# A change to a kernel

A Trainium2 kernel in raw Bass for eight cores. Each change is traced through the code before it is run; then its result is given, and at the end why.

## The inputs

From the reference program:

~~~python
kernel_name = 'mk_sandwich_d1_jaxref_2048_d97cb2'
~~~

The reference program's inputs, by name, type and shape, before any split over the cores:

~~~text
L0_attn_x: float32 [2, 8192, 2048]
L0_attn_q_a_w: float32 [2048, 1536]
L0_attn_q_a_ln_w: float32 [1536]
L0_attn_q_b_w: float32 [1536, 3072]
L0_attn_kv_a_w: float32 [2048, 576]
L0_attn_kv_a_ln_w: float32 [512]
L0_attn_kv_b_w: float32 [512, 4096]
L0_attn_o_w: float32 [2048, 2048]
L0_ffn_SU_ug: float32 [2048]
L0_ffn_SU_dp: float32 [8192]
L0_ffn_Wscale_ug: float32 [16384]
L0_ffn_Wscale_dp: float32 [2048]
L0_ffn_W_up: float32 [8192, 2048]
L0_ffn_W_gate: float32 [8192, 2048]
L0_ffn_W_down: float32 [2048, 8192]
~~~

## The kernel

This version passes the check below. Parts that the changes do not touch are left out, as marked.

~~~python
import contextlib
import math
import numpy as np
import ml_dtypes
import concourse.bass as bass
import concourse.mybir as mybir
from concourse.bass_utils import run_bass_kernel_spmd
F32 = mybir.dt.float32
BF16 = mybir.dt.bfloat16
AF = mybir.ActivationFunctionType
ALU = mybir.AluOpType
AX = mybir.AxisListType
D = 2048
# ... lines 14 to 19 left out
INTER = 8192
# ... lines 21 to 25 left out
NC_ = 8
T = 8192
OWN = T // 4
NT = OWN // 128
NKT = T // 128
NCH = OWN // 512
LIMS = [16 * (s + 1) for s in range(NCH)]
ENGINES = 5
def build_program():
    nc = bass.Bass("TRN2", target_bir_lowering=False)
    def din(name, shape, dt):
        return nc.dram_tensor(name, shape, dt, kind="ExternalInput")
    x_own = din("x_own", [OWN, D], F32)
    x_batch = din("x_batch", [T, D], F32)
    q_a_w = din("q_a_w", [D, QL], F32)
    q_b_w = din("q_b_w", [QL, H * QK], F32)
# ... lines 42 to 56 stand in the diff
    sin16_own = din("sin16_own", [OWN, 512], F32)
    h128 = din("h128", [128, 128], F32)
# ... lines 59 to 62 left out
    fconst = din("fconst", [128, 4], F32)
    out = nc.dram_tensor("out", [OWN, D], F32, kind="ExternalOutput")
# ... lines 65 to 79 stand in the diff
            return ar.ap().bitcast(BF16)[:, 2 * off:2 * off + n]
        onesb = sbuf("onesb", [128, 128], BF16)
        identb = sbuf("identb", [128, 128], BF16)
        identf = sbuf("identf", [128, 128], F32)
        h128f = sbuf("h128f", [128, 128], F32)
        hsu_sb = sbuf("hsu_sb", [128, 16 * 128], BF16)
        h128b_sb = sbuf("h128b_sb", [128, 128], BF16)
        colscr = sbuf("colscr", [128, 256], F32)
# ... lines 88 to 94 stand in the diff
        bnst = sbuf("bnst", [128, 24], F32)
        mvt = sbuf("mvt", [128, 2], F32)
        rstdt = sbuf("rstdt", [128, 4], F32)
        sstat = sbuf("sstat", [128, 16], F32)
        fc = sbuf("fc", [128, 4], F32)
# ... lines 100 to 104 left out
        g1 = ctx.enter_context(nc.psum_tensor("g1", [128, 1024], F32))
        g2 = ctx.enter_context(nc.psum_tensor("g2", [128, 1024], F32))
        g3 = ctx.enter_context(nc.psum_tensor("g3", [128, 512], F32))
        g4 = ctx.enter_context(nc.psum_tensor("g4", [128, 512], F32))
        g5 = ctx.enter_context(nc.psum_tensor("g5", [128, 512], F32))
        g6 = ctx.enter_context(nc.psum_tensor("g6", [128, 512], F32))
        psA = g3.ap().bitcast(BF16)
        psB = g4.ap().bitcast(BF16)
# ... lines 113 to 115 left out
        def stage_end(e, n):
            e.drain().then_inc(s_stage, 1)
            e.wait_ge(s_stage, ENGINES * n)
# ... lines 119 to 123 left out
        def bn_stats4(e, src, done):
            for j in range(4):
                e.bn_stats(out=bnst[:, j * 6:(j + 1) * 6], in_=src[:, j * 512:(j + 1) * 512])
            e.drain()
            e.bn_aggr(out=mvt[:, 0:2], in_=bnst[:, :]).then_inc(done, 1)
        def ln_rstd(e, done):
            e.activation(out=rstdt[:, 0:1], in_=mvt[:, 1:2], func=AF.Ln, bias=fc[:, 0:1])
            e.drain()
            e.activation(out=rstdt[:, 1:2], in_=rstdt[:, 0:1], func=AF.Exp,
                         scale=-0.5).then_inc(done, 1)
        def evict16(e, dst, done):
            e.copy(out=dst[:, 0:1024], in_=psA[:, :])
            e.drain()
            e.copy(out=dst[:, 1024:2048], in_=psB[:, :]).then_inc(done, 1)
        s_const = sem("s_const")
        s_folded = sem("s_folded")
        N_CONST = 12
# ... lines 141 to 147 stand in the diff
            e.dma_start(out=colscr[:, 0:64], in_=su_dp_cols.ap()).then_inc(s_const, 16)
        def const_dve(e):
# ... lines 150 to 152 left out
            e.tensor_tensor(out=upsc_cols[:, :], in0=upsc_cols[:, :], in1=colscr[:, 0:64],
                            op=ALU.mult)
            for c in range(16):
# ... lines 156 to 162 stand in the diff
        qan_own = vbf(AR1, 12288, 12 * OWN)
        qan3 = qan_own.rearrange("p (c t) -> p c t", c=12)
# ... lines 165 to 183 left out
        def a_dve(e):
            for i in range(NT):
                xt = AR2[:, (i % 2) * 2048:(i % 2) * 2048 + 2048]
# ... lines 187 to 189 left out
                e.tensor_scalar(out=ln1tm, in0=xt, scalar1=mvt[:, 0:1], scalar2=rstdt[:, 1:2],
                                op0=ALU.subtract, op1=ALU.mult).then_inc(a_ln, 1)
# ... lines 192 to 200 left out
                e.tensor_tensor(out=sstat[:, 4:5], in0=sstat[:, 3:4], in1=sstat[:, 2:3],
                                op=ALU.add).then_inc(a_ssq, 1)
                e.wait_ge(a_qrstd, i + 1)
                e.tensor_scalar(out=ln1tm[:, 0:1536], in0=qatmp, scalar1=rstdt[:, 2:3],
                                scalar2=None, op0=ALU.mult).then_inc(a_qan, 1)
        def a_act(e):
            e.wait_ge(s_const, 16 * N_CONST)
            for i in range(NT):
# ... lines 209 to 216 left out
                e.copy(out=qatmp[:, 1024:1536], in_=ps4[:, :]).then_inc(a_tmp, 1)
                e.wait_ge(a_ssq, i + 1)
                e.activation(out=rstdt[:, 3:4], in_=sstat[:, 4:5], func=AF.Ln, scale=1.0 / QL,
                             bias=fc[:, 1:2])
                e.drain()
                e.activation(out=rstdt[:, 2:3], in_=rstdt[:, 3:4], func=AF.Exp, scale=-0.5,
                             bias=fc[:, 2:3]).then_inc(a_qrstd, 1)
# ... lines 224 to 227 left out
                e.copy(out=qan3[:, 8:12, i * 128:(i + 1) * 128],
                       in_=psB[:, 0:512].rearrange("p (c t) -> p c t", c=4)).then_inc(a_qev, 1)
# ... lines 230 to 267 left out
        def b_sync(e):
# ... lines 269 to 278 left out
            e.wait_ge(b_sp[0], 16 * (NT // 2))
            e.wait_ge(b_sp[1], 16 * (NT // 2))
        def b_pe(e):
            e.wait_ge(b_fold, 1)
            for t in range(NT):
                if t >= 2:
                    e.wait_ge(b_sp[t % 2], 16 * (t // 2))
                for half in range(2):
                    if t > 0 or half > 0:
                        e.wait_ge(b_ev, 2 * t + half)
# ... lines 289 to 297 left out
            e.transpose(g5[0:16, 0:128], colscr[:, 64:80], identf[:, :]).then_inc(b_t1, 1)
# ... lines 299 to 655 left out
        def d_dve(e):
            for u, (hp, w) in enumerate(UNITS):
# ... lines 658 to 719 left out
                for hl in range(2):
# ... lines 721 to 724 left out
                    e.tensor_tensor(out=outh[hl][:, :], in0=psO[hl][:, :], in1=bcf[hl][:, :],
                                    op=ALU.mult).then_inc(d_out[hl], 1)
# ... lines 727 to 772 left out
        def e_pe(e):
            def tail(w):
                for tau in range(2):
                    i = 2 * w + tau
                    if tau == 0:
                        e.wait_ge(e_ev, min(w + 2, NW2))
                    if i > 0:
                        e.wait_ge(e_at, i)
                    for dc in range(16):
                        t = e.transpose((g1 if dc < 8 else g2)[:, (dc % 8) * 128:(dc % 8) * 128 + 128],
                                        aofb[w % 2][:, dc * 256 + tau * 128:dc * 256 + (tau + 1) * 128],
                                        identf[:, :])
                    t.then_inc(e_tp, 1)
            e.wait_ge(e_ow, 16)
            for w in range(NW2):
# ... lines 788 to 795 left out
                for dc in range(16):
                    pst, col = psdc(dc)
# ... lines 798 to 806 left out
        def e_act(e):
            def tail(w):
                for tau in range(2):
                    i = 2 * w + tau
                    e.wait_ge(e_tp, i + 1)
                    if i >= 2:
                        e.wait_ge(e_ln, i - 1)
                    e.copy(out=atm2[tau][:, 0:1024], in_=g1[:, :])
                    e.drain()
                    e.copy(out=atm2[tau][:, 1024:2048], in_=g2[:, :]).then_inc(e_at, 1)
                    e.wait_ge(e_bn, i + 1)
                    ln_rstd(e, e_rstd)
            for w in range(NW2):
# ... lines 820 to 827 left out
                e.copy(out=a[:, 3584:4096], in_=g6[:, :]).then_inc(e_ev, 1)
# ... lines 829 to 831 left out
        def e_dve(e):
            for i in range(NT):
                w, tau = i // 2, i % 2
# ... lines 835 to 841 left out
                e.wait_ge(e_xb[w % 2], 16 * (2 * (w // 2) + tau + 1))
                n = 2 * (w // 2) + tau
                if n > 0:
                    e.wait_ge(e_st[w % 2], 16 * n)
# ... lines 846 to 897 stand in the diff
            for i in range(NT):
                if i >= 1:
                    e.wait_ge(g_ln, i)
                e.dma_start(out=xb3[:, :], in_=x2d[i * 128:(i + 1) * 128, :]).then_inc(g_x, 16)
        def g_dve(e):
            for w in range(NCH):
# ... lines 904 to 913 left out
                for st in range(4):
                    step = 1 << st
                    for c in range(16):
                        dst = nxt[c][:, :] if st < 3 else h_sb[:, c * OWN + w * 512:
# ... lines 918 to 924 left out
        def g_act(e):
            for w in range(NCH):
                for tau in range(4):
                    i = w * 4 + tau
                    e.wait_ge(g_bn, i + 1)
                    ln_rstd(e, g_rstd)
                    e.wait_ge(g_tp, i + 1)
                    if w > 0:
                        e.wait_ge(g_mm, 16 * w)
                    e.copy(out=ln3v[:, 0:8, tau * 128:(tau + 1) * 128],
                           in_=psA[:, :].rearrange("p (c t) -> p c t", c=8))
                    e.drain()
                    e.copy(out=ln3v[:, 8:16, tau * 128:(tau + 1) * 128],
                           in_=psB[:, :].rearrange("p (c t) -> p c t", c=8)).then_inc(g_fm, 1)
                if w > 0:
                    e.wait_ge(g_h, w)
                for c in range(16):
                    e.wait_ge(g_mm, 16 * w + c + 1)
                    e.copy(out=fA[c][:, :], in_=(g5, g6)[c % 2][:, :]).then_inc(g_ev, 1)
        def g_pe(e):
            for w in range(NCH):
                for tau in range(4):
                    i = w * 4 + tau
                    e.wait_ge(g_ln, i + 1)
                    if i > 0:
                        e.wait_ge(g_fm, i)
                    transposes16(e, ln3tm, identb, g_tp)
                e.wait_ge(g_fm, 4 * (w + 1))
                for c in range(16):
                    n = 16 * w + c
                    if n >= 2:
                        e.wait_ge(g_ev, n - 1)
# ... lines 957 to 1194 stand in the diff
                a_pe(e)
                stage_end(e, 1)
# ... lines 1197 to 1199 left out
                stage_end(e, 3)
                d_pe(e)
# ... lines 1202 to 1213 stand in the diff
                a_act(e)
                stage_end(e, 1)
# ... lines 1216 to 1218 left out
                stage_end(e, 3)
                d_act(e)
# ... lines 1221 to 1232 stand in the diff
                const_dve(e)
                a_dve(e)
# ... lines 1235 to 1239 left out
                d_dve(e)
# ... lines 1241 to 1251 stand in the diff
                a_pool(e)
# ... lines 1253 to 1257 left out
                d_pool(e)
# ... lines 1259 to 1269 stand in the diff
                a_sp(e)
# ... lines 1271 to 1275 left out
                d_sp(e)
# ... lines 1277 to 1288 stand in the diff
    x = np.ascontiguousarray(np.asarray(inputs["L0_attn_x"], dtype=np.float32)
                             .reshape(2 * T, D))
    q_a_w = np.ascontiguousarray(inputs["L0_attn_q_a_w"], dtype=np.float32)
    q_b_w = np.asarray(inputs["L0_attn_q_b_w"], dtype=np.float32)
# ... lines 1293 to 1301 stand in the diff
    su_dp = np.asarray(inputs["L0_ffn_SU_dp"], dtype=np.float32)
    wsc_ug = np.asarray(inputs["L0_ffn_Wscale_ug"], dtype=np.float32)
    wsc_dp = np.asarray(inputs["L0_ffn_Wscale_dp"], dtype=np.float32)
# ... lines 1305 to 1309 left out
    def hmat(m):
        Hm = np.array([[1.0]], dtype=np.float32)
# ... lines 1312 to 1317 stand in the diff
    ident_f = np.eye(128, dtype=np.float32)
    def cols(v, npart=128):
        return np.ascontiguousarray(v.reshape(-1, npart).T.astype(np.float32))
    in_maps = []
    for r in range(NC_):
# ... lines 1323 to 1339 left out
        mp = {
            "x_own": np.ascontiguousarray(xb[own_rows]),
            "x_batch": np.ascontiguousarray(xb),
# ... lines 1343 to 1352 stand in the diff
            "h128": H128m, "ones_bf": ones_b, "ident_bf": ident_b,
            "ident_f32": ident_f, "masks_in": np.ascontiguousarray(mk),
# ... lines 1355 to 1370 left out
def kernel(**inputs):
    in_maps = _host_inputs(inputs)
    nc = build_program()
    res = run_bass_kernel_spmd(nc, in_maps, core_ids=list(range(NC_)))
    shards = [res.results[r]["out"] for r in range(NC_)]
    return _assemble(shards)
~~~

## The check

Each version is built for the chip and then run in the instruction-level simulator with its race detector on. The run must end, and the outputs must be finite and agree with the reference within bounds. A version can fail by a data race, a semaphore race, a deadlock, NaN or inf, wrong values, a read of memory that it has not written, or a refusal by the build. The simulator fills memory that was never written with NaN and refuses most reads of bytes that still belong to an earlier tile. The race detector takes semaphore waits and drains, with what follows from them, as order. Queue order serves between TensorE's matmuls and transposes, except in the row-tile case below; on another engine it does not order a compute instruction's write after an earlier compute instruction's read, whatever the distance. It also counts as data races, when nothing orders them, two engines on one PSUM bank and 32-partition quadrant, reads included; two matmuls from different row tiles of one tiling mode into one bank and quadrant; and two Pool instructions in which different Q7 cores both read or both write the same 16 partitions, the cores being counted from each operand's start partition. A wait on an engine's compute instruction covers its earlier compute instructions. Most reads of SBUF or PSUM bytes last written under another tensor's name are refused, padding included.

## Change 1, to the kernel above

~~~diff
--- before.py
+++ after.py
@@ -42,15 +42,15 @@
     kv_a_w = din("kv_a_w", [D, KVL + ROPE], F32)
     kv_b_w = din("kv_b_w", [KVL, H * 256], F32)
     o_w = din("o_w", [D, D], F32)
-    w_up = din("w_up", [INTER, D], F32)
-    w_gate = din("w_gate", [INTER, D], F32)
-    w_down = din("w_down", [D, INTER], F32)
+    wug = din("wug", [2 * INTER, D], F32)
+    wdn = din("wdn", [INTER, D], F32)
     wq_cols = din("wq_cols", [128, QL // 128], F32)
     wkv_cols = din("wkv_cols", [128, KVL // 128], F32)
     su_ug_cols = din("su_ug_cols", [128, 16], F32)
     su_dp_cols = din("su_dp_cols", [128, 64], F32)
     wsc_ug_cols = din("wsc_ug_cols", [128, 128], F32)
-    wsc_dp_cols = din("wsc_dp_cols", [128, 16], F32)
+    wsc_dp_bc = din("wsc_dp_bc", [128, D], F32)
+    m64_in = din("m64_in", [128, 128], BF16)
     cos_all = din("cos_all", [T, 32], F32)
     sin_all = din("sin_all", [T, 32], F32)
     cos16_own = din("cos16_own", [OWN, 512], F32)
@@ -65,15 +65,15 @@
     qspill = nc.dram_tensor("qspill", [OWN, H * QK], BF16)
     ospill = nc.dram_tensor("ospill", [H * VD, OWN], BF16)
     x2d = nc.dram_tensor("x2d", [OWN, D], F32)
-    y2d = nc.dram_tensor("y2d", [INTER, OWN], BF16)
-    wdTd = nc.dram_tensor("wdTd", [INTER, D], BF16)
+    zd = nc.dram_tensor("zd", [INTER, OWN], BF16)
+    wdp = nc.dram_tensor("wdp", [INTER, D], BF16)
     with contextlib.ExitStack() as ctx:
         def sbuf(name, shape, dt):
             return ctx.enter_context(nc.sbuf_tensor(name, shape, dt))
         def sem(name):
             return ctx.enter_context(nc.semaphore(name))
         AR1 = sbuf("AR1", [128, 24576], F32)
-        AR2 = sbuf("AR2", [128, 20480], F32)
+        AR2 = sbuf("AR2", [128, 24576], F32)
         def v32(ar, off, n):
             return ar[:, off:off + n]
         def vbf(ar, off, n):
@@ -88,7 +88,11 @@
         rowscr = sbuf("rowscr", [16, 512], F32)
         upsc_cols = sbuf("upsc_cols", [128, 64], F32)
         wscg_cols = sbuf("wscg_cols", [128, 64], F32)
-        wscdp_sb = sbuf("wscdp_sb", [128, 16], F32)
+        m64 = sbuf("m64", [128, 128], BF16)
+        bns8 = sbuf("bns8", [128, 192], F32)
+        mv8 = sbuf("mv8", [128, 16], F32)
+        rst8 = sbuf("rst8", [128, 16], F32)
+        nmr8 = sbuf("nmr8", [128, 8], F32)
         wqc_sb = sbuf("wqc_sb", [128, 12], F32)
         wkvc_sb = sbuf("wkvc_sb", [128, 4], F32)
         suug_sb = sbuf("suug_sb", [128, 16], F32)
@@ -141,7 +145,7 @@
         def const_sp(e):
             for dst, src in ((onesb, ones_bf), (identb, ident_bf), (identf, ident_f32),
                              (h128f, h128), (wqc_sb, wq_cols), (wkvc_sb, wkv_cols),
-                             (suug_sb, su_ug_cols), (wscdp_sb, wsc_dp_cols), (fc, fconst)):
+                             (suug_sb, su_ug_cols), (m64, m64_in), (fc, fconst)):
                 e.dma_start(out=dst[:, :], in_=src.ap()).then_inc(s_const, 16)
             e.dma_start(out=upsc_cols[:, :], in_=wsc_ug_cols.ap()[:, 0:64]).then_inc(s_const, 16)
             e.dma_start(out=wscg_cols[:, :], in_=wsc_ug_cols.ap()[:, 64:128]).then_inc(s_const, 16)
@@ -156,7 +160,7 @@
                 e.tensor_scalar(out=hsu_sb[:, c * 128:(c + 1) * 128], in0=h128f[:, :],
                                 scalar1=suug_sb[:, c:c + 1], scalar2=1.0 / math.sqrt(2048.0),
                                 op0=ALU.mult, op1=ALU.mult)
-            e.tensor_scalar(out=h128b_sb[:, :], in0=h128f[:, :], scalar1=1.0 / math.sqrt(8192.0),
+            e.tensor_scalar(out=h128b_sb[:, :], in0=h128f[:, :], scalar1=0.125,
                             scalar2=None, op0=ALU.mult).then_inc(s_folded, 1)
             e.drain()
         qaw_bf = vbf(AR1, 0, 16 * 1536)
@@ -846,52 +850,13 @@
                 e.tensor_tensor(out=x2t[w % 2][:, :], in0=lnout[:, :],
                                 in1=AR2[:, (w % 2) * 2048:(w % 2) * 2048 + 2048],
                                 op=ALU.add).then_inc(e_x2, 1)
-        wdnat = [vbf(AR1, s * 4096, 8192) for s in range(2)]
-        wdTs = [vbf(AR1, 8192 + s * 4096, 8192) for s in range(2)]
-        f_wd = [sem("f_wd0"), sem("f_wd1")]
-        f_tp, f_ev = sem("f_tp"), sem("f_ev")
-        f_st = [sem("f_st0"), sem("f_st1")]
-        def f_pool(e):
-            for ob in range(16):
-                if ob >= 2:
-                    e.wait_ge(f_tp, 8 * (ob - 1))
-                e.dma_start(out=wdnat[ob % 2][:, :], in_=w_down[ob * 128:(ob + 1) * 128, :]
-                            ).then_inc(f_wd[ob % 2], 16)
-        def f_pe(e):
-            for ob in range(16):
-                e.wait_ge(f_wd[ob % 2], 16 * (ob // 2 + 1))
-                for grp in range(8):
-                    n = ob * 8 + grp
-                    if n >= 2:
-                        e.wait_ge(f_ev, n - 1)
-                    for j in range(8):
-                        k = grp * 8 + j
-                        t = e.transpose((psA, psB)[grp % 2][:, j * 128:(j + 1) * 128],
-                                        wdnat[ob % 2][:, k * 128:(k + 1) * 128], identb[:, :])
-                    t.then_inc(f_tp, 1)
-        def f_act(e):
-            for ob in range(16):
-                if ob >= 2:
-                    e.wait_ge(f_st[ob % 2], 16 * (ob // 2))
-                for grp in range(8):
-                    e.wait_ge(f_tp, ob * 8 + grp + 1)
-                    e.copy(out=wdTs[ob % 2][:, grp * 1024:(grp + 1) * 1024],
-                           in_=(psA, psB)[grp % 2][:, :]).then_inc(f_ev, 1)
-        def f_sp(e):
-            for ob in range(16):
-                e.wait_ge(f_ev, 8 * (ob + 1))
-                e.dma_start(out=wdTd[:, ob * 128:(ob + 1) * 128].rearrange("(fc p) o -> p fc o", p=128),
-                            in_=wdTs[ob % 2].rearrange("p (fc o) -> p fc o", fc=64)
-                            ).then_inc(f_st[ob % 2], 16)
-            e.wait_ge(f_st[0], 16 * 8)
-            e.wait_ge(f_st[1], 16 * 8)
-        h_sb = vbf(AR1, 0, 16 * OWN)
+        h_sb = vbf(AR2, 0, 16 * OWN)
+        fA = [v32(AR1, c * 512, 512) for c in range(16)]
+        fB = [v32(AR1, 8192 + c * 512, 512) for c in range(16)]
         ln3fm = vbf(AR1, 16384, 16 * 512)
         ln3v = ln3fm.rearrange("p (c t) -> p c t", c=16)
         ln3tm = vbf(AR1, 20480, 2048)
         xb3 = v32(AR1, 21504, 2048)
-        fA = [v32(AR2, c * 512, 512) for c in range(16)]
-        fB = [v32(AR2, 8192 + c * 512, 512) for c in range(16)]
         g_x, g_bn, g_rstd, g_ln = sem("g_x"), sem("g_bn"), sem("g_rstd"), sem("g_ln")
         g_tp, g_fm, g_mm, g_ev, g_h = sem("g_tp"), sem("g_fm"), sem("g_mm"), sem("g_ev"), sem("g_h")
         def g_sp(e):
@@ -957,238 +922,318 @@
                     e.matmul((g5, g6)[c % 2][:, :], hsu_sb[:, c * 128:(c + 1) * 128],
                              ln3fm[:, c * 512:(c + 1) * 512], start=True, stop=True
                              ).then_inc(g_mm, 1)
-        wnat_up = [vbf(AR2, s * 1024, 2048) for s in range(2)]
-        wnat_gt = [vbf(AR2, 2048 + s * 1024, 2048) for s in range(2)]
-        uplhsT = [vbf(AR2, 4096 + s * 1024, 2048) for s in range(2)]
-        gtlhsT = [vbf(AR2, 6144 + s * 1024, 2048) for s in range(2)]
-        sgate = [v32(AR2, 8192, 512), v32(AR2, 11520, 512)]
-        upsb = [v32(AR2, 8704, 512), v32(AR2, 12032, 512)]
-        midb = [vbf(AR2, 9216, 512), vbf(AR2, 12544, 512)]
-        y2st = [vbf(AR2, 9472 + s * 1024, 2048) for s in range(2)]
-        psUG = [(g5.ap(), g6.ap()), (g2.ap()[:, 0:512], g2.ap()[:, 512:1024])]
-        h_w = [sem("h_w0"), sem("h_w1")]
-        h_tp, h_tev, h_ug, h_silu, h_mid, h_y, h_yev = (sem("h_tp"), sem("h_tev"), sem("h_ug"),
-                                                        sem("h_silu"), sem("h_mid"), sem("h_y"),
-                                                        sem("h_yev"))
-        h_st = [sem("h_st0"), sem("h_st1")]
         NF = INTER // 128
+        ZRES = 36
+        P0 = [vbf(AR1, a * 512, 1024) for a in range(ZRES)]
+        P1 = [vbf(AR2, a * 512, 1024) for a in range(NF - ZRES)]
+        zc = P0 + P1
+        wdf = [vbf(AR1, 18432 + s * 1024, 2048) for s in range(2)]
+        wdo = [vbf(AR1, 20480 + s * 1024, 2048) for s in range(2)]
+        wsc_bc = v32(AR1, 22528, 2048)
+        ring = [vbf(AR2, 16384 + s * 1024, 2048) for s in range(4)]
+        sg = [v32(AR2, 20480 + s * 512, 512) for s in range(2)]
+        mid = [vbf(AR2, 21504 + s * 256, 512) for s in range(2)]
+        zst = [vbf(AR2, 22016 + s * 512, 1024) for s in range(2)]
+        psU = [g1.ap()[:, 0:512], g2.ap()[:, 0:512]]
+        psG = [g1.ap()[:, 512:1024], g2.ap()[:, 512:1024]]
+        psY = [g3, g4]
+        psF = [g5, g6]
+        h_w = [sem(f"h_w{s}") for s in range(4)]
+        h_wd = [sem("h_wd0"), sem("h_wd1")]
+        h_wsc = sem("h_wsc")
+        h_gate, h_up, h_silu, h_mid = sem("h_gate"), sem("h_up"), sem("h_silu"), sem("h_mid")
+        h_y, h_yev, h_f, h_fev = sem("h_y"), sem("h_yev"), sem("h_f"), sem("h_fev")
+        h_wst = [sem("h_wst0"), sem("h_wst1")]
+        h_zst = [sem("h_zst0"), sem("h_zst1")]
+        def folds_at(f, w):
+            if w > 1 or f == 0:
+                return []
+            if f == NF - 1:
+                return [(f - 1 + w, q) for q in range(4)]
+            return [(f - 1, 2 * w), (f - 1, 2 * w + 1)]
+        def h_ring_load(e, f):
+            for k in range(2):
+                if f >= 2:
+                    e.wait_ge(h_up, 4 * (f - 1))
+                e.dma_start(out=ring[(2 * f + k) % 4][:, :], in_=wug[(2 * f + k) * 128:
+                                                                   (2 * f + k + 1) * 128, :]
+                            ).then_inc(h_w[(2 * f + k) % 4], 16)
+        def h_pool_early(e):
+            h_ring_load(e, 0)
+            h_ring_load(e, 1)
         def h_pool(e):
             for f in range(NF):
                 if f >= 2:
-                    e.wait_ge(h_tp, 2 * (f - 1))
-                e.dma_start(out=wnat_up[f % 2][:, :], in_=w_up[f * 128:(f + 1) * 128, :]
-                            ).then_inc(h_w[f % 2], 16)
-                e.dma_start(out=wnat_gt[f % 2][:, :], in_=w_gate[f * 128:(f + 1) * 128, :]
-                            ).then_inc(h_w[f % 2], 16)
+                    h_ring_load(e, f)
+                    e.wait_ge(h_f, 4 * (f - 1))
+                e.dma_start(out=wdf[f % 2][:, :], in_=wdn[f * 128:(f + 1) * 128, :]
+                            ).then_inc(h_wd[f % 2], 16)
         def h_pe(e):
             def had(n):
                 e.wait_ge(h_mid, n + 1)
-                if n > 0:
-                    e.wait_ge(h_yev, n)
-                e.matmul(g1[:, 0:512], h128b_sb[:, :], midb[n % 2][:, :], start=True, stop=True
+                if n >= 2:
+                    e.wait_ge(h_yev, n - 1)
+                e.matmul(psY[n % 2][:, :], h128b_sb[:, :], mid[n % 2][:, :], start=True, stop=True
                          ).then_inc(h_y, 1)
+            def fold(f, q):
+                if q == 0:
+                    e.wait_ge(h_wd[f % 2], 16 * (f // 2 + 1))
+                if 4 * f + q >= 2:
+                    e.wait_ge(h_fev, 4 * f + q - 1)
+                e.matmul(psF[q % 2][:, :], m64[:, :], wdf[f % 2][:, q * 512:(q + 1) * 512],
+                         start=True, stop=True).then_inc(h_f, 1)
             for f in range(NF):
-                e.wait_ge(h_w[f % 2], 32 * (f // 2 + 1))
-                for k, wnat in enumerate((wnat_up, wnat_gt)):
-                    if f > 0 or k > 0:
-                        e.wait_ge(h_tev, 2 * f + k)
-                    for j in range(16):
-                        t = e.transpose((psA, psB)[j % 2][:, (j // 2) * 128:(j // 2) * 128 + 128],
-                                        wnat[f % 2][:, j * 128:(j + 1) * 128], identb[:, :])
-                    t.then_inc(h_tp, 1)
-                e.wait_ge(h_tev, 2 * f + 2)
                 for w in range(NCH):
                     n = f * NCH + w
-                    pu, pg = psUG[w % 2]
+                    for ff, q in folds_at(f, w):
+                        fold(ff, q)
                     if n >= 2:
                         e.wait_ge(h_mid, n - 1)
-                        e.wait_ge(h_silu, n - 1)
-                    for wt, pst in ((uplhsT, pu), (gtlhsT, pg)):
-                        for c in range(16):
-                            m = e.matmul(pst[:, :], wt[f % 2][:, c * 128:(c + 1) * 128],
-                                         h_sb[:, c * OWN + w * 512:c * OWN + (w + 1) * 512],
-                                         start=(c == 0), stop=(c == 15))
-                    m.then_inc(h_ug, 1)
-                    if w > 0:
+                    if w == 0:
+                        e.wait_ge(h_w[(2 * f + 1) % 4], 16 * ((2 * f + 1) // 4 + 1))
+                    for c in range(16):
+                        m = e.matmul(psG[w % 2], ring[(2 * f + 1) % 4][:, c * 128:(c + 1) * 128],
+                                     h_sb[:, c * OWN + w * 512:c * OWN + (w + 1) * 512],
+                                     start=(c == 0), stop=(c == 15))
+                    m.then_inc(h_gate, 1)
+                    if w == 0:
+                        e.wait_ge(h_w[(2 * f) % 4], 16 * ((2 * f) // 4 + 1))
+                    for c in range(16):
+                        m = e.matmul(psU[w % 2], ring[(2 * f) % 4][:, c * 128:(c + 1) * 128],
+                                     h_sb[:, c * OWN + w * 512:c * OWN + (w + 1) * 512],
+                                     start=(c == 0), stop=(c == 15))
+                    m.then_inc(h_up, 1)
+                    if n > 0:
                         had(n - 1)
-                had(f * NCH + NCH - 1)
+            had(NF * NCH - 1)
         def h_act(e):
-            def had_evict(n):
-                w = n % NCH
+            def evict(n):
+                f, w = n // NCH, n % NCH
+                if w == 0 and f > ZRES:
+                    e.wait_ge(h_zst[0], 16 * (f - ZRES))
+                if w == 2 and f > 0:
+                    e.wait_ge(h_zst[1], 16 * f)
+                dst = zst[w // 2] if (w >= 2 or f >= ZRES) else zc[f]
                 e.wait_ge(h_y, n + 1)
-                e.copy(out=y2st[(n // NCH) % 2][:, w * 512:(w + 1) * 512], in_=g1[:, 0:512]
+                e.copy(out=dst[:, (w % 2) * 512:(w % 2) * 512 + 512], in_=psY[n % 2][:, :]
                        ).then_inc(h_yev, 1)
-            for f in range(NF):
-                for k, wt in enumerate((uplhsT, gtlhsT)):
-                    e.wait_ge(h_tp, 2 * f + k + 1)
-                    v = wt[f % 2].rearrange("p (c t) -> p c t", c=16)
-                    e.copy(out=v[:, 0:16:2, :], in_=psA[:, :].rearrange("p (c t) -> p c t", c=8))
-                    e.drain()
-                    e.copy(out=v[:, 1:16:2, :], in_=psB[:, :].rearrange("p (c t) -> p c t", c=8)
-                           ).then_inc(h_tev, 1)
-                if f >= 2:
-                    e.wait_ge(h_st[f % 2], 16 * (f // 2))
-                for w in range(NCH):
-                    n = f * NCH + w
-                    if w > 0:
-                        had_evict(n - 1)
-                    e.wait_ge(h_ug, n + 1)
-                    if n >= 2:
-                        e.wait_ge(h_mid, n - 1)
-                    e.activation(out=sgate[w % 2][:, :], in_=psUG[w % 2][1][:, :], func=AF.Silu,
-                                 scale=wscg_cols[:, f:f + 1]).then_inc(h_silu, 1)
-                had_evict(f * NCH + NCH - 1)
+            for n in range(NF * NCH):
+                f = n // NCH
+                e.wait_ge(h_gate, n + 1)
+                if n >= 2:
+                    e.wait_ge(h_mid, n - 1)
+                e.activation(out=sg[n % 2][:, :], in_=psG[n % 2], func=AF.Silu,
+                             scale=wscg_cols[:, f:f + 1]).then_inc(h_silu, 1)
+                if n > 0:
+                    evict(n - 1)
+            evict(NF * NCH - 1)
         def h_dve(e):
+            def fold_evict(f, q):
+                if f >= 2 and q == 0:
+                    e.wait_ge(h_wst[f % 2], 16 * (f // 2))
+                e.wait_ge(h_f, 4 * f + q + 1)
+                e.scalar_tensor_tensor(out=wdo[f % 2][:, q * 512:(q + 1) * 512],
+                                       in0=psF[q % 2][:, :], scalar=math.sqrt(0.5),
+                                       in1=wsc_bc[:, q * 512:(q + 1) * 512],
+                                       op0=ALU.mult, op1=ALU.mult).then_inc(h_fev, 1)
+            e.wait_ge(h_wsc, 16)
             for n in range(NF * NCH):
                 f, w = n // NCH, n % NCH
-                e.wait_ge(h_ug, n + 1)
-                e.tensor_scalar(out=upsb[w % 2][:, :], in0=psUG[w % 2][0][:, :],
-                                scalar1=upsc_cols[:, f:f + 1], scalar2=None, op0=ALU.mult)
-                e.drain()
+                for ff, q in folds_at(f, w):
+                    fold_evict(ff, q)
+                e.wait_ge(h_up, n + 1)
                 e.wait_ge(h_silu, n + 1)
                 if n >= 2:
                     e.wait_ge(h_y, n - 1)
-                e.tensor_tensor(out=midb[w % 2][:, :], in0=upsb[w % 2][:, :], in1=sgate[w % 2][:, :],
-                                op=ALU.mult).then_inc(h_mid, 1)
+                e.scalar_tensor_tensor(out=mid[n % 2][:, :], in0=psU[n % 2],
+                                       scalar=upsc_cols[:, f:f + 1], in1=sg[n % 2][:, :],
+                                       op0=ALU.mult, op1=ALU.mult).then_inc(h_mid, 1)
         def h_sp(e):
+            e.dma_start(out=wsc_bc[:, :], in_=wsc_dp_bc.ap()).then_inc(h_wsc, 16)
+            def fold_store(f):
+                e.wait_ge(h_fev, 4 * f + 4)
+                e.dma_start(out=wdp[f * 128:(f + 1) * 128, :], in_=wdo[f % 2][:, :]
+                            ).then_inc(h_wst[f % 2], 16)
             for f in range(NF):
-                e.wait_ge(h_yev, NCH * (f + 1))
-                e.dma_start(out=y2d[f * 128:(f + 1) * 128, 0:OWN], in_=y2st[f % 2][:, 0:OWN]
-                            ).then_inc(h_st[f % 2], 16)
-            e.wait_ge(h_st[0], 16 * (NF // 2))
-            e.wait_ge(h_st[1], 16 * (NF // 2))
-        NW3 = OWN // 256
-        z_sb = [vbf(AR1, s * 8192, 64 * 256) for s in range(2)]
-        ffo = vbf(AR1, 16384, 16 * 256)
-        atm3 = v32(AR1, 18432, 2048)
-        x2b = v32(AR1, 20480, 2048)
-        wdl = [vbf(AR1, 22528 + s * 1024, 2048) for s in range(2)]
-        y2w = vbf(AR2, 0, 64 * 256)
-        pA = [vbf(AR2, 8192 + c * 128, 256) for c in range(64)]
-        pB = [vbf(AR2, c * 128, 256) for c in range(64)]
-        i_y, i_z = sem("i_y"), sem("i_z")
-        i_wd = [sem("i_wd0"), sem("i_wd1")]
-        i_wfree, i_mm, i_ev = sem("i_wfree"), sem("i_mm"), sem("i_ev")
-        i_tp, i_at, i_bn, i_rstd, i_x2, i_x3, i_out = (sem("i_tp"), sem("i_at"), sem("i_bn"),
-                                                       sem("i_rstd"), sem("i_x2"), sem("i_x3"),
-                                                       sem("i_out"))
-        def ps8(oc):
-            if oc < 4:
-                return (g1, g2)[oc // 2], (oc % 2) * 512
-            return (g3, g4, g5, g6)[oc - 4], 0
+                if f > 0:
+                    fold_store(f - 1)
+                if f == NF - 1:
+                    fold_store(f)
+                if f >= ZRES:
+                    e.wait_ge(h_yev, NCH * f + 2)
+                    e.dma_start(out=zd[f * 128:(f + 1) * 128, 0:1024], in_=zst[0][:, :]
+                                ).then_inc(h_zst[0], 16)
+                e.wait_ge(h_yev, NCH * f + 4)
+                e.dma_start(out=zd[f * 128:(f + 1) * 128, 1024:2048], in_=zst[1][:, :]
+                            ).then_inc(h_zst[1], 16)
+        stash = ([vbf(AR1, 18432 + t * 1024, 2048) for t in range(6)]
+                 + [vbf(AR2, 14336 + t * 1024, 2048) for t in range(2)])
+        xt = [v32(AR2, 20480 + s * 2048, 2048) for s in range(2)]
+        xq = [v32(AR1, t * 2048, 2048) for t in range(8)]
+        psD = [g1.ap()[:, 0:512], g1.ap()[:, 512:1024], g2.ap()[:, 0:512], g2.ap()[:, 512:1024],
+               g3.ap(), g4.ap(), g5.ap(), g6.ap()]
+        NS = 16
+        i_w = [sem(f"i_w{s}") for s in range(4)]
+        NZ0 = (NF - ZRES) // 4
+        i_z = [sem(f"i_z{s}") for s in range(4)]
+        i_mm, i_acc, i_ev, i_bs = sem("i_mm"), sem("i_acc"), sem("i_ev"), sem("i_bs")
+        i_bn, i_rstd, i_nmr, i_nrm, i_x3 = (sem("i_bn"), sem("i_rstd"), sem("i_nmr"), sem("i_nrm"),
+                                            sem("i_x3"))
+        i_x2 = sem("i_x2")
+        i_xq = [sem(f"i_xq{t}") for t in range(2)]
+        i_out = sem("i_out")
+        def wait_slot_used(e, k):
+            g, aq = k // NS, k % NS
+            if aq == NS - 1:
+                e.wait_ge(i_acc, 8 * (g + 1))
+            else:
+                e.wait_ge(i_mm, (NS - 1) * g + aq + 1)
+        def i_sp(e):
+            for k in range(8 * NS):
+                g, aq = k // NS, k % NS
+                if k == 0:
+                    e.wait_ge(h_up, 4 * (NF - 1))
+                    e.wait_ge(h_wst[0], 16 * (NF // 2))
+                    e.wait_ge(h_wst[1], 16 * (NF // 2))
+                elif k == 2:
+                    e.wait_ge(h_up, 4 * NF)
+                elif k >= 4:
+                    wait_slot_used(e, k - 4)
+                e.dma_start(out=ring[k % 4].rearrange("p (a o) -> p a o", a=4),
+                            in_=wdp.ap().rearrange("(b a) o -> b a o", a=64)[
+                                :, aq * 4:(aq + 1) * 4, (g % 4) * 512:(g % 4 + 1) * 512]
+                            ).then_inc(i_w[k % 4], 16)
+        def i_pool(e):
+            e.wait_ge(h_up, 4 * NF)
+            e.wait_ge(h_zst[0], 16 * (NF - ZRES))
+            for s in range(NZ0):
+                a = ZRES + 4 * s
+                if s >= 4:
+                    e.wait_ge(i_z[s % 4], 16 * (s // 4))
+                e.dma_start(out=AR2.ap().bitcast(BF16)[:, s * 4096:(s + 1) * 4096].rearrange(
+                                "p (a t) -> p a t", t=1024),
+                            in_=zd[a * 128:(a + 4) * 128, 0:1024].rearrange("(a p) t -> p a t", p=128)
+                            ).then_inc(i_z[s % 4], 16)
+            e.wait_ge(h_y, NF * NCH)
+            e.wait_ge(h_zst[1], 16 * NF)
+            e.dma_start(out=xt[0][:, :], in_=x2d[0:128, :]).then_inc(i_x2, 16)
+            for s in range(NS):
+                q = NZ0 + s
+                wait_slot_used(e, 3 * NS + s)
+                e.wait_ge(i_z[q % 4], 16 * (q // 4))
+                ar, col = (AR1, s * 4 * 1024) if s * 4 < ZRES else (AR2, (s * 4 - ZRES) * 1024)
+                e.dma_start(out=ar.ap().bitcast(BF16)[:, col:col + 4096].rearrange(
+                                "p (a t) -> p a t", t=1024),
+                            in_=zd[s * 512:(s + 1) * 512, 1024:2048].rearrange(
+                                "(a p) t -> p a t", p=128)).then_inc(i_z[q % 4], 16)
+            for t in range(8):
+                e.wait_ge(i_x3, t + 1)
+                e.dma_start(out=out[t * 128:(t + 1) * 128, :], in_=xt[1][:, :]).then_inc(i_out, 16)
+                if t < 7:
+                    e.dma_start(out=xt[0][:, :], in_=x2d[(t + 1) * 128:(t + 2) * 128, :]
+                                ).then_inc(i_x2, 16)
+            for t in range(8):
+                wait_slot_used(e, 7 * NS + t)
+                if t >= 2:
+                    e.wait_ge(i_xq[t % 2], 16 * (t // 2))
+                e.dma_start(out=xq[t][:, :], in_=x2d[(8 + t) * 128:(9 + t) * 128, :]
+                            ).then_inc(i_xq[t % 2], 16)
+            for t in range(8):
+                e.wait_ge(i_x3, 9 + t)
+                e.dma_start(out=out[(8 + t) * 128:(9 + t) * 128, :], in_=xq[t][:, :]
+                            ).then_inc(i_out, 16)
+            e.wait_ge(i_out, 16 * NT)
         def i_pe(e):
-            for w in range(NW3):
-                e.wait_ge(i_z, w + 1)
-                for half in range(2):
-                    n = 2 * w + half
-                    if n > 0:
-                        e.wait_ge(i_ev, n)
-                    if half == 0 and w > 0:
-                        e.wait_ge(i_at, 2 * w)
-                    for fg in range(32):
-                        k = n * 32 + fg
-                        e.wait_ge(i_wd[fg % 2], 16 * (k // 2 + 1))
-                        for fi in range(2):
-                            f = fg * 2 + fi
-                            for oc in range(8):
-                                pst, col = ps8(oc)
-                                m = e.matmul(pst[:, col:col + 256],
-                                             wdl[fg % 2][:, fi * 1024 + oc * 128:fi * 1024 + (oc + 1) * 128],
-                                             z_sb[w % 2][:, f * 256:(f + 1) * 256],
-                                             start=(f == 0), stop=(f == 63))
-                        m.then_inc(i_wfree, 1)
-                for tau in range(2):
-                    if tau == 0:
-                        e.wait_ge(i_ev, 2 * w + 2)
-                    if w + tau > 0:
-                        e.wait_ge(i_at, 2 * w + tau)
-                    for j in range(16):
-                        t = e.transpose((psA if j < 8 else psB)[:, (j % 8) * 128:(j % 8) * 128 + 128],
-                                        ffo[:, j * 256 + tau * 128:j * 256 + (tau + 1) * 128],
-                                        identb[:, :])
-                    t.then_inc(i_tp, 1)
+            def mm(k, t, ai):
+                aq = k % NS
+                a = aq * 4 + ai
+                return e.matmul(psD[t], zc[a][:, t * 128:(t + 1) * 128],
+                                ring[k % 4][:, ai * 512:(ai + 1) * 512],
+                                start=(a == 0), stop=(a == 63))
+            e.wait_ge(h_fev, 4 * NF)
+            e.wait_ge(h_yev, 4 * NF)
+            for k in range(8 * NS):
+                g, aq = k // NS, k % NS
+                e.wait_ge(i_w[k % 4], 16 * (k // 4 + 1))
+                if g == 0 and aq >= ZRES // 4:
+                    q = aq - ZRES // 4
+                    e.wait_ge(i_z[q % 4], 16 * (q // 4 + 1))
+                if g == 4:
+                    q = NZ0 + aq
+                    e.wait_ge(i_z[q % 4], 16 * (q // 4 + 1))
+                if aq == 0 or aq == NS - 1:
+                    for t in range(8):
+                        if aq == 0 and g > 0:
+                            e.wait_ge(i_ev, 8 * (g - 1) + t + 1)
+                            e.wait_ge(i_bs, 8 * (g - 1) + t + 1)
+                        for ai in range(4):
+                            m = mm(k, t, ai)
+                        if aq == NS - 1:
+                            m.then_inc(i_acc, 1)
+                    if aq == 0:
+                        m.then_inc(i_mm, 1)
+                else:
+                    for ai in range(4):
+                        for t in range(8):
+                            m = mm(k, t, ai)
+                    m.then_inc(i_mm, 1)
         def i_act(e):
-            e.dma_start(out=y2w.rearrange("p (c t) -> p c t", c=64),
-                        in_=y2d[:, 0:256].rearrange("(c p) t -> p c t", p=128)).then_inc(i_y, 16)
-            for w in range(NW3):
-                for half in range(2):
-                    n = 2 * w + half
-                    e.wait_ge(i_wfree, 32 * (n + 1))
-                    if half == 0 and w > 0:
-                        e.wait_ge(i_tp, 2 * w)
-                    for oc in range(8):
-                        pst, col = ps8(oc)
-                        g = half * 8 + oc
-                        if oc == 7:
-                            e.drain()
-                        a = e.activation(out=ffo[:, g * 256:(g + 1) * 256], in_=pst[:, col:col + 256],
-                                         func=AF.Copy, scale=wscdp_sb[:, g:g + 1])
-                    a.then_inc(i_ev, 1)
-                if w + 1 < NW3:
-                    e.wait_ge(i_z, w + 1)
-                    e.dma_start(out=y2w.rearrange("p (c t) -> p c t", c=64),
-                                in_=y2d[:, (w + 1) * 256:(w + 2) * 256].rearrange(
-                                    "(c p) t -> p c t", p=128)).then_inc(i_y, 16)
-                for tau in range(2):
-                    i = 2 * w + tau
-                    e.wait_ge(i_tp, i + 1)
-                    if i > 0:
-                        e.wait_ge(i_out, 16 * i)
-                    e.copy(out=atm3[:, 0:1024], in_=psA[:, :])
+            def tail(j):
+                t = j % 8
+                e.wait_ge(i_bn, j + 1)
+                e.activation(out=rst8[:, t:t + 1], in_=mv8[:, 2 * t + 1:2 * t + 2], func=AF.Ln,
+                             bias=fc[:, 0:1])
+                e.drain()
+                e.activation(out=rst8[:, 8 + t:9 + t], in_=rst8[:, t:t + 1], func=AF.Exp,
+                             scale=-0.5).then_inc(i_rstd, 1)
+                dst = xt[1] if j < 8 else xt[j % 2]
+                e.wait_ge(i_nmr, j + 1)
+                if 0 < j < 8:
+                    e.wait_ge(i_out, 16 * j)
+                elif j == 8:
+                    e.wait_ge(i_x3, 8)
+                elif j == 9:
+                    e.wait_ge(i_out, 16 * 8)
+                elif j > 9:
+                    e.wait_ge(i_x3, j - 1)
+                e.activation(out=dst[:, :], in_=stash[t][:, :], func=AF.Identity,
+                             scale=rst8[:, 8 + t:9 + t], bias=nmr8[:, t:t + 1]).then_inc(i_nrm, 1)
+            e.wait_ge(h_zst[1], 16 * NF)
+            for g in range(8):
+                for t in range(8):
+                    e.wait_ge(i_acc, 8 * g + t + 1)
+                    e.copy(out=stash[t][:, (g % 4) * 512:(g % 4 + 1) * 512], in_=psD[t]
+                           ).then_inc(i_ev, 1)
+                if g % 4 == 3:
+                    for t in range(8):
+                        tail((g // 4) * 8 + t)
+        def i_dve(e):
+            def tail(j):
+                t = j % 8
+                e.bn_aggr(out=mv8[:, 2 * t:2 * t + 2], in_=bns8[:, t * 24:(t + 1) * 24]
+                          ).then_inc(i_bn, 1)
+                e.wait_ge(i_rstd, j + 1)
+                e.scalar_tensor_tensor(out=nmr8[:, t:t + 1], in0=mv8[:, 2 * t:2 * t + 1], scalar=-1.0,
+                                       in1=rst8[:, 8 + t:9 + t], op0=ALU.mult, op1=ALU.mult
+                                       ).then_inc(i_nmr, 1)
+                if j < 8:
+                    e.wait_ge(i_x2, 16 * (j + 1))
+                    dst, nrm, res = xt[1], xt[1], xt[0]
+                else:
+                    e.wait_ge(i_xq[t % 2], 16 * (t // 2 + 1))
+                    dst, nrm, res = xq[t], xt[j % 2], xq[t]
+                e.wait_ge(i_nrm, j + 1)
+                e.tensor_tensor(out=dst[:, :], in0=nrm[:, :], in1=res[:, :], op=ALU.add
+                                ).then_inc(i_x3, 1)
+            for g in range(8):
+                for t in range(8):
+                    e.wait_ge(i_acc, 8 * g + t + 1)
+                    e.bn_stats(out=bns8[:, t * 24 + (g % 4) * 6:t * 24 + (g % 4) * 6 + 6], in_=psD[t]
+                               ).then_inc(i_bs, 1)
+                if g % 4 == 3:
                     e.drain()
-                    e.copy(out=atm3[:, 1024:2048], in_=psB[:, :]).then_inc(i_at, 1)
-                    e.wait_ge(i_bn, i + 1)
-                    ln_rstd(e, i_rstd)
-        def i_dve(e):
-            def butterfly(w):
-                e.wait_ge(i_y, 16 * (w + 1))
-                if w >= 2:
-                    e.wait_ge(i_wfree, 64 * (w - 1))
-                for st in range(6):
-                    step = 1 << st
-                    src = pA if st % 2 else pB
-                    for c in range(64):
-                        dst = (z_sb[w % 2][:, c * 256:(c + 1) * 256] if st == 5
-                               else (pB if st % 2 else pA)[c][:, :])
-                        t = e.tensor_tensor(out=dst, in0=src[c & ~step][:, :], in1=src[c | step][:, :],
-                                            op=ALU.subtract if c & step else ALU.add)
-                    if st == 5:
-                        t.then_inc(i_z, 1)
-                    e.drain()
-            butterfly(0)
-            for w in range(NW3):
-                if w + 1 < NW3:
-                    butterfly(w + 1)
-                for tau in range(2):
-                    i = 2 * w + tau
-                    e.wait_ge(i_at, i + 1)
-                    bn_stats4(e, atm3, i_bn)
-                    e.wait_ge(i_rstd, i + 1)
-                    e.tensor_scalar(out=atm3[:, :], in0=atm3[:, :], scalar1=mvt[:, 0:1],
-                                    scalar2=rstdt[:, 1:2], op0=ALU.subtract, op1=ALU.mult)
-                    e.drain()
-                    e.wait_ge(i_x2, 16 * (i + 1))
-                    e.tensor_tensor(out=atm3[:, :], in0=atm3[:, :], in1=x2b[:, :], op=ALU.add
-                                    ).then_inc(i_x3, 1)
-        def i_sp(e):
-            for w in range(NW3):
-                for half in range(2):
-                    for fg in range(32):
-                        k = (2 * w + half) * 32 + fg
-                        if k >= 2:
-                            e.wait_ge(i_wfree, k - 1)
-                        e.dma_start(out=wdl[fg % 2][:, 0:2048].rearrange("p (f n) -> p f n", f=2),
-                                    in_=wdTd[fg * 256:(fg + 1) * 256,
-                                             half * 1024:(half + 1) * 1024].rearrange(
-                                        "(f p) n -> p f n", p=128)).then_inc(i_wd[fg % 2], 16)
-                for tau in range(2):
-                    i = 2 * w + tau
-                    if i > 0:
-                        e.wait_ge(i_x3, i)
-                    e.dma_start(out=x2b[:, :], in_=x2d[i * 128:(i + 1) * 128, :]).then_inc(i_x2, 16)
-                    e.wait_ge(i_x3, i + 1)
-                    e.dma_start(out=out[i * 128:(i + 1) * 128, :], in_=atm3[:, :]).then_inc(i_out, 16)
-            e.wait_ge(i_out, 16 * NT)
+                    for t in range(8):
+                        tail((g // 4) * 8 + t)
         with nc.Block() as block:
             @block.tensor
             def _(e):
@@ -1202,12 +1247,9 @@
                 stage_end(e, 4)
                 e_pe(e)
                 stage_end(e, 5)
-                f_pe(e)
+                g_pe(e)
                 stage_end(e, 6)
-                g_pe(e)
-                stage_end(e, 7)
                 h_pe(e)
-                stage_end(e, 8)
                 i_pe(e)
             @block.scalar
             def _(e):
@@ -1221,12 +1263,9 @@
                 stage_end(e, 4)
                 e_act(e)
                 stage_end(e, 5)
-                f_act(e)
+                g_act(e)
                 stage_end(e, 6)
-                g_act(e)
-                stage_end(e, 7)
                 h_act(e)
-                stage_end(e, 8)
                 i_act(e)
             @block.vector
             def _(e):
@@ -1241,11 +1280,9 @@
                 stage_end(e, 4)
                 e_dve(e)
                 stage_end(e, 5)
+                g_dve(e)
                 stage_end(e, 6)
-                g_dve(e)
-                stage_end(e, 7)
                 h_dve(e)
-                stage_end(e, 8)
                 i_dve(e)
             @block.gpsimd
             def _(e):
@@ -1259,11 +1296,10 @@
                 stage_end(e, 4)
                 e_pool(e)
                 stage_end(e, 5)
-                f_pool(e)
+                h_pool_early(e)
                 stage_end(e, 6)
-                stage_end(e, 7)
                 h_pool(e)
-                stage_end(e, 8)
+                i_pool(e)
             @block.sync
             def _(e):
                 const_sp(e)
@@ -1277,12 +1313,9 @@
                 stage_end(e, 4)
                 e_sp(e)
                 stage_end(e, 5)
-                f_sp(e)
+                g_sp(e)
                 stage_end(e, 6)
-                g_sp(e)
-                stage_end(e, 7)
                 h_sp(e)
-                stage_end(e, 8)
                 i_sp(e)
     return nc
 def _host_inputs(inputs):
@@ -1293,9 +1326,14 @@
     kv_a_w = np.ascontiguousarray(inputs["L0_attn_kv_a_w"], dtype=np.float32)
     kv_b_w = np.asarray(inputs["L0_attn_kv_b_w"], dtype=np.float32)
     o_w = np.ascontiguousarray(inputs["L0_attn_o_w"], dtype=np.float32)
-    w_up = np.ascontiguousarray(inputs["L0_ffn_W_up"], dtype=np.float32)
-    w_gate = np.ascontiguousarray(inputs["L0_ffn_W_gate"], dtype=np.float32)
-    w_down = np.ascontiguousarray(inputs["L0_ffn_W_down"], dtype=np.float32)
+    w_up = np.asarray(inputs["L0_ffn_W_up"], dtype=np.float32)
+    w_gate = np.asarray(inputs["L0_ffn_W_gate"], dtype=np.float32)
+    w_down = np.asarray(inputs["L0_ffn_W_down"], dtype=np.float32)
+    wug = np.ascontiguousarray(
+        np.stack([w_up, w_gate]).reshape(2, 64, 128, 16, 128).transpose(1, 0, 4, 3, 2)
+    ).reshape(2 * INTER, D)
+    wdn = np.ascontiguousarray(
+        w_down.reshape(D, 64, 64, 2).transpose(2, 3, 1, 0)).reshape(INTER, D)
     wq = np.asarray(inputs["L0_attn_q_a_ln_w"], dtype=np.float32)
     wkv = np.asarray(inputs["L0_attn_kv_a_ln_w"], dtype=np.float32)
     su_ug = np.asarray(inputs["L0_ffn_SU_ug"], dtype=np.float32)
@@ -1312,6 +1350,8 @@
         while Hm.shape[0] < m:
             Hm = np.block([[Hm, Hm], [Hm, -Hm]])
         return Hm
+    m64 = (np.kron(np.eye(2), hmat(64)) / 8.0).astype(ml_dtypes.bfloat16)
+    wsc_dp_bc = np.ascontiguousarray(np.broadcast_to(wsc_dp, (128, D)))
     H128m = np.ascontiguousarray(hmat(128).astype(np.float32))
     ones_b = np.ones((128, 128), dtype=ml_dtypes.bfloat16)
     ident_b = np.eye(128, dtype=ml_dtypes.bfloat16)
@@ -1343,10 +1383,10 @@
             "q_a_w": q_a_w, "q_b_w": np.ascontiguousarray(q_b_w),
             "kv_a_w": kv_a_w, "kv_b_w": np.ascontiguousarray(kv_b_w),
             "o_w": o_w,
-            "w_up": w_up, "w_gate": w_gate, "w_down": w_down,
+            "wug": wug, "wdn": wdn,
             "wq_cols": cols(wq), "wkv_cols": cols(wkv),
             "su_ug_cols": cols(su_ug), "su_dp_cols": cols(su_dp),
-            "wsc_ug_cols": cols(wsc_ug), "wsc_dp_cols": cols(wsc_dp),
+            "wsc_ug_cols": cols(wsc_ug), "wsc_dp_bc": wsc_dp_bc, "m64_in": m64,
             "cos_all": cos_t, "sin_all": sin_t,
             "cos16_own": np.ascontiguousarray(cos16),
             "sin16_own": np.ascontiguousarray(sin16),
~~~

### Trace

1. The diff in order.
   - Inputs: `wug`, `wdn`, `wsc_dp_bc`, `m64_in` replace the old FFN inputs. DRAM `zd` and `wdp` replace `y2d` and `wdTd`.
   - SBUF: AR2 grows to 24576 columns. `m64`, `bns8`, `mv8`, `rst8`, `nmr8` are new and `wscdp_sb` is gone.
   - `const_sp` loads `m64`; `h128b_sb` is scaled by 0.125.
   - Stage f goes. `h_sb` moves to AR2; `fA` and `fB` move to AR1.
   - Stage h is rewritten: `ring`, `sg`, `mid`, `zst`, `wdf`, `wdo`; PSUM `psU`, `psG`, `psY`, `psF`; new `h_*` semaphores.
   - Stage i is rewritten: `stash`, `xt`, `xq`, `psD`, and the `i_*` semaphores.
   - Blocks: stages renumbered, `h_pool_early` added, no `stage_end` between h and i.
   - Host: weights repacked, `m64` built.

2. Space. AR1 and AR2 are 98304 bytes each, 196608 together. The printed small tensors add about 11 KB, against about 212,800 usable. Lines 100 to 104 are left out, so the total cannot be formed. `N_CONST` still matches: 9 loop loads, two for `upsc_cols` and `wscg_cols`, one for `colscr`, 12 in all.

3. Host layout and values. A `wdn` row is p*64+c, so tile f holds two p values with 64 c each, and `kron(eye(2), hmat(64))` mixes c within each p. `wdp` viewed as `(b a) o`, a=64, gives partition p and chunk c, matching `zc[a]`. The scale is 0.125 · (1/8) · sqrt(0.5) = 1/sqrt(8192). `wug` rows f*256+k*128+p agree with ring slot 2f+k. The arithmetic holds.

4. Does early ring loading disturb stage g? The ring occupies AR2 columns 16384 to 20480, while `h_sb` ends at 16384. `fA`, `fB`, `ln3fm`, `ln3tm` and `xb3` end at AR1 column 23552. There is no overlap, and `stage_end(e, 5)` precedes the load.

5. Stage h, PE and its partners.
   - At n=2 the PE waits `h_mid >= 1`. That mid read `psU[0]` and itself waited for `h_silu >= 1`, so `psG[0]` is free as well.
   - `had(n)` waits `h_yev >= n-1`, which frees `psY[n%2]`.
   - Fold index m=4f+q waits `h_fev >= m-1`, which frees `psF[q%2]`.
   - `folds_at(63, 0)` gives the four folds of 62 and `folds_at(63, 1)` those of 63: 256 in total.
   - Ring load f waits `h_up >= 4*(f-1)`, the last use of tile f-2. Gate precedes up on the PE, so both slots are free.

6. Can stage h deadlock at the end? ACT's evict for f=63, w=0 needs `h_zst[0] >= 16*27`, supplied by SP's iteration 62. SP's iteration 63 needs `h_fev >= 256`, reached by DVE at n=253, whose `h_wst[1] >= 16*31` comes from `fold_store(61)` in iteration 62. No cycle appears.

7. Hand-over to i without a barrier. SP's k=0 load waits `h_up >= 252`, which frees ring slots 0 and 1; k=2 waits 256. `wdp` reads follow both `h_wst` totals of 16*32. Pool's writes over `h_sb` follow `h_up >= 256`. `stash` over `wdf`, `wdo` and `wsc_bc` follows `i_acc`, behind PE's `h_fev` wait and, through `i_w`, the `h_wst` totals.

8. Chunk counts in i. Pool's second-half load s waits for use of slot 48+s and for `i_z[q%4] >= 16*(q//4)`. q=7 waits 16 on `i_z[3]`, posted by q=3. At g=4 the PE waits for q=7+aq. These agree.

9. PSUM readers in i. ACT runs `e.wait_ge(i_acc, 8 * g + t + 1)` and then `e.copy(out=stash[t]..., in_=psD[t])`. DVE runs the same wait and then `e.bn_stats(out=bns8[...], in_=psD[t])`. Is anything between the two? For g=0, t=0 both pass at `i_acc >= 1` and both read `g1[:, 0:512]`, one bank, all four quadrants. ACT's earlier `h_zst[1]` wait concerns neither `i_bs` nor DVE. ACT never waits on `i_bs`, and DVE never waits on `i_ev`. Only the PE consumes those two, before reusing the bank. So ScalarE and VectorE read one bank × quadrant unordered. The Trainium skill's PSUM page says that every pairing of two different engines on one bank × quadrant collides, ScalarE-read with VectorE-read included. The same holds for all 64 (g, t) pairs.

10. Reuse of `stash` by ACT. `tail(7)` reads `stash[7]` in its Identity activation; at g=4, t=7 ACT writes `stash[7]` after `i_acc >= 40`. PE's g=4 matmuls need `i_ev` and `i_bs` up to 32, both posted before the tails, plus `i_w` and `i_z`, none of which depends on `i_nrm`. The drain inside `tail(7)` precedes that read. This is a second unordered pair, met later.

11. `i_out`. At j=9 ACT waits `i_out >= 128`. Pool may already have issued the j=8 store after `i_x3 >= 9`, with no wait for the j=7 store to land. Since DMA completions on one queue are not ordered, increments of the ninth store can help meet that wait. This wait is in the final tail.

12. Small operands of the tails. `bn_aggr` follows a drain. `nmr8` is computed after `i_rstd`, which follows `i_bn`, and ACT waits `i_nmr` before using it. `bns8` rewritten at g=4 comes after DVE's `i_rstd` waits. These close.

13. Weighing. Stage h and the hand-over appear ordered. The first fault expected is at g=0, t=0 of stage i, where ACT's copy and DVE's `bn_stats` are unordered on one PSUM bank on every schedule. The `stash[7]` overwrite and the `i_out` wait come after it. The forecast is a data race by PSUM bank conflict.

Verdict before the run: it fails with a data race (chance of passing: 4 in 100).

### Result

The version failed with a data race.

~~~text
PsumBankConflict: PSUM bank conflict (core 0): DVE READ(g1) and the earlier Activation READ(g1) both use PSUM bank 0, partitions 0-31, and nothing orders them: the earlier instruction is Activation instruction #4083 and engine DVE is only synchronized with Activation instructions through #4082.
Prior Instruction I-51997 : ACT TensorCopy out=[dt.bfloat16@AR1_set+36864:[[49152, 128], [1, 512]]] in=[dt.float32@g1_set:[[1024, 128], [1, 512]]]  update:S[i_ev]++1
Current Instruction I-65841 : DVE BNStats out=[dt.float32@bns8_set:[[192, 128], [1, 6]]] in=[dt.float32@g1_set:[[1024, 128], [1, 512]]]  update:S[i_bs]++1
~~~

## Trying a fix

Step 9 found this: Activation #4083 is `i_act`'s copy into AR1, DVE's BNStats the `i_dve` reader, both on g1 bank 0 after `i_acc`. Waiting for `i_ev` in DVE orders the pair. Steps 10 and 11 need a drain and a Pool `i_out` wait.

~~~diff
--- before.py
+++ after.py
@@ -1139,4 +1139,5 @@
                 e.dma_start(out=xq[t][:, :], in_=x2d[(8 + t) * 128:(9 + t) * 128, :]
                             ).then_inc(i_xq[t % 2], 16)
+            e.wait_ge(i_out, 16 * 8)
             for t in range(8):
                 e.wait_ge(i_x3, 9 + t)
@@ -1208,4 +1209,5 @@
                     for t in range(8):
                         tail((g // 4) * 8 + t)
+                    e.drain()
         def i_dve(e):
             def tail(j):
@@ -1228,5 +1230,5 @@
             for g in range(8):
                 for t in range(8):
-                    e.wait_ge(i_acc, 8 * g + t + 1)
+                    e.wait_ge(i_ev, 8 * g + t + 1)
                     e.bn_stats(out=bns8[:, t * 24 + (g % 4) * 6:t * 24 + (g % 4) * 6 + 6], in_=psD[t]
                                ).then_inc(i_bs, 1)
~~~

`i_ev` reaches 8g+t+1 after ACT's copy, itself behind `i_acc`, so every bank has ordered readers; ACT posts all eight before its tails, so no cycle forms. The drain covers `stash[7]`, and the ninth store now follows the eight counted completions. Counts in stages h and i recount cleanly. The remaining risk is a fault beyond the stopping point, or wrong values. Chance of passing: 82 in 100.

The patched version passed the check.

The pass confirms the cure: each `bn_stats` follows its bank's `i_acc` and ACT copy; the patched version was not run on a chip. It gives up the two readers' overlap. The PE's `i_ev` wait is now implied by `i_bs`. The drain suits step 10, though no run tested a hunk alone. "Steps 10 and 11 need a drain and a Pool `i_out` wait" goes too far for step 11: on a chip the eight stores have already landed before the ninth is issued, so there that wait is surplus order.

## Why change 1 failed

The deciding rule, in the check and on the Trainium skill's PSUM page, is that two engines must not touch one bank and 32-partition quadrant together, reads included. Before the change ACT was stage i's only PSUM reader; DVE read `atm3` in SBUF, behind `i_at`.

A chip would be harmed wherever the two reads overlap: the page measured that pairing as `PSUM_COLLISION` on 20/20 executes, mostly with wrong data. This kernel on a chip: not run.

The trace in hindsight. The forecast of the trace was right, and step 9 decided it.

Step 11 is false for a chip in "increments of the ninth store can help meet that wait". That store needs `i_x3 >= 9`, hence DVE's wait on `i_xq[0]` for 16. The load behind it is queued on Pool after the eighth store. By the Trainium skill's DMA page each of the 16 engines posts its increment after all its earlier writes, so `i_out` already stands at 128. Step 13 repeats the error by listing the `i_out` wait as a fault. Whether the race detector would report that wait is not shown, since the failed run stopped earlier and the patched one has the extra wait.

Step 10 stands under the check's rules. The patched version closes it with a drain, though no run printed that pair. Step 2 rested on left-out lines for the total.

To carry over. When a change gives one PSUM bank and quadrant two readers on different engines, check that some chain of waits orders one read after the other; a shared wait on the matmul orders neither against the other.
